# A change to a kernel

A Trainium2 kernel in raw Bass. Each change is traced through the code before it is run; then its result is given, and at the end why.

## The inputs

From the reference program:

~~~python
kernel_name = 'mk_gnn_resnorm_d2_gnn_r32_b40e53'
~~~

The reference program's inputs, by name, type and shape:

~~~text
x: float32 [1250, 512]
src: int32 [20000]
dst: int32 [20000]
edge_attr_32: float32 [20000, 32]
edge_attr_4: float32 [20000, 4]
L0_gnn_W: float32 [512, 512]
L0_gnn_b: float32 [512]
L0_gnn_a: float32 [1024, 1]
L1_gnn_W_pre0: float32 [128, 128]
L1_gnn_b_pre0: float32 [128]
L1_gnn_W_pre1: float32 [128, 128]
L1_gnn_W_nd0: float32 [128, 128]
L1_gnn_b_nd0: float32 [128]
L1_gnn_W_nd1: float32 [128, 128]
L1_gnn_W_g1: float32 [256, 256]
L1_gnn_b_g1: float32 [256]
L1_gnn_W_g2: float32 [256, 256]
L1_gnn_b_g2: float32 [256]
L1_gnn_W_f1: float32 [32, 32]
L1_gnn_W_f2: float32 [32, 512]
L1_gnn_W_s1: float32 [384, 32]
L1_gnn_W_s2: float32 [32, 512]
L1_gnn_W_o0: float32 [128, 128]
L1_gnn_b_o0: float32 [128]
L1_gnn_W_o1: float32 [128, 128]
~~~

## The kernel

This version passes the check below. Parts that the changes do not touch are left out, as marked.

~~~python
import numpy as np
import concourse.bass as bass
from concourse import mybir
from contextlib import ExitStack
F32 = mybir.dt.float32
F32R = mybir.dt.float32r
I32 = mybir.dt.int32
ALU = mybir.AluOpType
ACT = mybir.ActivationFunctionType
AX = mybir.AxisListType
N, D, E = 1250, 512, 20000
MUL, HID, EA, SH = 128, 32, 32, 4
P = 128
NB = -(-N // P)
NPAD = NB * P
LASTN = N - (NB - 1) * P
EP = P
EC = -(-E // EP)
EPAD = EP * EC - E
GE = 2 * P
NT = (E + EPAD + NB * (P - 1)) // P
NG = -(-NT // 2)
NT = 2 * NG
MIX = NB // 2
FAST = NG - MIX
FILL = 22
ROW = EA + SH + 2
IL, JD = EA, EA + SH + 1
XT = D + 2
TC, ONE = D, D + 1
TW = D + 3 * MUL
R = 4
U = 8
assert U % R == 0
SLOPE = 0.1
EPS = 1e-5
NS = 16
ECP = -(-EC // (2 * NS)) * (2 * NS)
LASTC = NS - (ECP - EC)
assert NS * EA == 512 and ECP - EC < NS
def build(nc, x, src, dst, edge_rows, W, b, a, W_pre0, b_pre0, W_pre1, W_nd0, b_nd0, W_nd1, W_g1, b_g1,
          W_g2, b_g2, W_f1, W_f2, W_s1, W_s2, W_o0, b_o0, W_o1, out):
    ctx = ExitStack()
    with ctx:
        def sb(name, shape, dt=F32, scope=ctx):
            return scope.enter_context(nc.sbuf_tensor(name, shape, dt))
        def sem(name):
            return ctx.enter_context(nc.semaphore(name))
        def after(eng, s_, count):
            if not (isinstance(count, int) and count <= 0):
                eng.wait_ge(s_, count)
        slots_d = nc.dram_tensor("slots_d", [P * NT, ROW], F32, kind="Internal").ap()
        f_d = nc.dram_tensor("f_d", [NG * 2 * ROW, P], F32, kind="Internal").ap()
        xt_d = nc.dram_tensor("xt_d", [NPAD, XT], F32, kind="Internal").ap()
        tab_d = nc.dram_tensor("tab_d", [NPAD, TW], F32, kind="Internal").ap()
        ident = sb("ident", [P, P])
        below = sb("below", [P, P])
        ones = sb("ones", [P, P])
        iota_i = sb("iota_i", [P, P], I32)
        iota = sb("iota", [P, P])
# ... lines 61 to 85 left out
        ring = sb("ring", [P, max(R * 2 * TW, U * 2 * XT)])
        er = ring[0:EP, 0:ECP * ROW].rearrange("p (c w) -> p c w", w=ROW)
        xg = ring[:, 0:U * 2 * XT].rearrange("p (r k w) -> p r k w", r=U, k=2)
        xj = ring[:, 0:R * 2 * TW].rearrange("p (r k w) -> p r k w", r=R, k=2)
        ed = sb("ed", [P, U, 2, ROW])
# ... lines 91 to 143 left out
        ps = ctx.enter_context(nc.psum_tensor("ps", [P, 8, 512], F32))
# ... lines 145 to 166 left out
        def link(eng, ins):
            vn[0] += 1
            ins.then_inc(vc, 1)
            eng.wait_ge(vc, vn[0])
        staged = sem("staged")
        issue = sem("issue")
# ... lines 173 to 186 left out
        NBATCH = ECP // NS
# ... lines 188 to 204 left out
        NLOADS = 32
        loads = [0]
        with nc.Block() as block:
# ... lines 208 to 309 left out
                def embed(q):
                    v.wait_ge(xw_ready, q + 1)
                    after(v, xt_out, q * 16)
                    v.tensor_tensor(xrow[:, 0:D], ps[:, 0, :], b_bc[:, :], ALU.add)
                    v.tensor_scalar(xrow[:, TC:TC + 1], score[:, 1, bass.ds(q, 1)], 1.0, None, ALU.mult).then_inc(xt_ready, 1)
                batches(v, rows, attention, scores, embed)
            @block.gpsimd
            def _(g):
                g.memset(wf_diag, 0.0).then_inc(consts, 1)
                g.memset(xt[:, NB - 1, :], 0.0).then_inc(consts, 1)
                g.iota(iota_i[:, :], [[1, P]], base=0, channel_multiplier=0).then_inc(pool_c, 1)
                g.iota(pcol_i[:, :], [[0, 1]], base=0, channel_multiplier=1).then_inc(pool_c, 1)
                g.memset(ident[:, :], 0.0).then_inc(pool_c, 1)
                g.memset(ones[:, :], 1.0).then_inc(pool_c, 1)
                g.memset(fill[:, :, :], 0.0).then_inc(pool_c, 1)
                g.wait_ge(pool_c, 5)
                g.tensor_copy(iota[:, :], iota_i[:, :]).then_inc(pool_c, 1)
                g.tensor_copy(pcol[:, :], pcol_i[:, :]).then_inc(pool_c, 1)
                g.affine_select(out=ident[:, :], in_=ident[:, :], compare_op=ALU.not_equal, fill=1.0, base=0,
                                pattern=[[-1, P]], channel_multiplier=1).then_inc(pool_c, 1)
                g.affine_select(out=below[:, :], in_=ones[:, :], compare_op=ALU.is_gt, fill=0.0, base=0,
                                pattern=[[1, P]], channel_multiplier=-1).then_inc(pool_c, 1)
                g.memset(fill[:, :, IL], -1.0).then_inc(fill_ready, 1)
                g.memset(half[:, :], 0.5).then_inc(pool_c, 1)
                g.memset(er[:, EC:ECP, :], 0.0)
                g.memset(rowpos[:, EC:ECP], 0)
                g.memset(loc_i[:, EC:ECP], 0)
                g.memset(si[:, 1, EC:ECP], 0).then_inc(tails, 1)
                g.memset(epsc[:, :], EPS).then_inc(pool_c, 1)
                g.memset(ones10[:, :], 1.0).then_inc(pool_c, 1)
                g.memset(acc[:, :, :], 0.0).then_inc(pool_c, 1)
                g.wait_ge(pool_c, 13)
                g.affine_select(out=acc[:, NB - 1, D:D + 1], in_=acc[:, NB - 1, D:D + 1], compare_op=ALU.is_gt, fill=1.0,
                                base=LASTN, pattern=[[0, 1]], channel_multiplier=-1).then_inc(pool_c, 1)
                g.wait_ge(filled, 16 * -(-NT // FILL))
                def scatter(b, h, columns):
                    g.wait_ge(staged, b + 1)
                    g.sem_inc(issue, 1)
                    for k in range(columns):
                        g.indirect_dma_start(slots_d[:, :], bass.IndirectOffsetOnAxis(ap=stage_pos[:, h, k:k + 1], axis=0),
                                             stage[:, h, k, :], None).then_inc(scattered[h], 16)
                with g.Fori(0, NBATCH // 2 - 1) as i:
                    for h in range(2):
                        scatter(i * 2 + h, h, NS)
                scatter(NBATCH - 2, 0, NS)
                scatter(NBATCH - 1, 1, LASTC)
                for h in range(2):
                    g.wait_ge(scattered[h], 16 * (EC - LASTC + NS) // 2 if h == 0 else 16 * ((EC - LASTC - NS) // 2 + LASTC))
            @block.scalar
            def _(act):
# ... lines 360 to 383 left out
                def attention():
                    def load(dst_, src_):
                        loads[0] += 1
                        act.dma_start(dst_, src_).then_inc(in_w, 16)
# ... lines 388 to 403 left out
                    act.wait_ge(wabc_ready, 1)
                    act.activation(wa_bc[:, :, :], ps[:, 0:2, :], ACT.Copy).then_inc(wabc_ready, 1)
                def scores():
                    act.wait_ge(sbc_ready, 1)
                    act.activation(s_bc[:, :, :].rearrange("p b n -> p (b n)"),
                                   ps[:, 2:5, :].rearrange("p b n -> p (b n)")[:, 0:NB * P], ACT.Copy).then_inc(sbc_ready, 1)
                def embed(q):
                    after(act, xs_turned, q)
                    act.sem_inc(issue_a, 1)
                    act.activation(xs, xt[:, bass.ds(q, 1), :].rearrange("p b n -> p (b n)"), ACT.Copy).then_inc(xs_ready, 1)
                    act.wait_ge(xs_turned, q + 1)
                    after(act, xw_ready, q)
                    act.activation(xsT, ps[:, 7, :], ACT.Copy).then_inc(xsT_ready, 1)
                batches(act, hidden_f, attention, scores, embed)
            @block.tensor
            def _(pe):
                pe.wait_ge(pool_c, 14)
                pe.wait_ge(rowtot_ready, 1)
                pe.matmul(ps[:, 3, 0:NB], ones[0:EP, :], rowtot[:, :], start=True, stop=True)
                pe.matmul(ps[0:EP, 4, 0:NB], below[0:EP, 0:EP], rowtot[:, :], start=True, stop=True).then_inc(base_ready, 1)
                pe.wait_ge(in_f, 64)
                def hidden_f(b, h):
                    pe.wait_ge(att_ready, b + 1)
                    after(pe, attT_ready, b)
                    for q in range(4):
                        mm = pe.transpose(ps[:, 5, EP * q:EP * q + EP], att[:, P * q:P * q + P], ident[0:EP, 0:EP])
                    mm.then_inc(att_turned, 1)
                    pe.wait_ge(attT_ready, b + 1)
                    after(pe, hf_used, b)
                    for q in range(4):
                        mm = pe.matmul(ps[0:EP, 6, P * q:P * q + P], attT[:, EP * q:EP * q + EP], wf_diag, start=True, stop=True)
                    mm.then_inc(hf_ready, 1)
                def attention():
                    pe.wait_ge(wa_ready, 1)
                    for h in range(2):
                        for c in range(4):
                            mm = pe.matmul(ps[:, h, P * c:P * c + P], wa[:, c, h:h + 1].to_broadcast([P, P]), ident[:, :],
                                           start=True, stop=True)
                    mm.then_inc(wabc_ready, 1)
                def scores():
                    pe.wait_ge(score_ready, 1)
                    for q in range(NB):
                        mm = pe.matmul(ps[:, 2 + q // 4, P * (q % 4):P * (q % 4) + P],
                                       score[:, 0, q:q + 1].to_broadcast([P, P]), ident[:, :], start=True, stop=True)
                    mm.then_inc(sbc_ready, 1)
                def embed(q):
                    pe.wait_ge(xs_ready, q + 1)
                    after(pe, xsT_ready, q)
                    for c in range(4):
                        mm = pe.transpose(ps[:, 7, P * c:P * c + P], xs[:, P * c:P * c + P], ident[:, :])
                    mm.then_inc(xs_turned, 1)
                    pe.wait_ge(xsT_ready, q + 1)
                    pe.wait_ge(wabc_ready, 2)
                    after(pe, xt_ready, q)
                    for c in range(4):
                        mm = pe.matmul(ps[:, 0, :], xsT[:, P * c:P * c + P], W_sb[:, c, :], start=(c == 0), stop=(c == 3))
                    mm.then_inc(xw_ready, 1)
                batches(pe, hidden_f, attention, scores, embed)
            @block.sync
            def _(sp):
                si_cols = slice(0, EC)
                sp.dma_start(si[:, 0, si_cols], src.rearrange("(p c) -> p c", p=EP)).then_inc(in_e, 16)
                sp.dma_start(si[:, 1, si_cols], dst.rearrange("(p c) -> p c", p=EP)).then_inc(in_d, 16)
                rows = edge_rows.rearrange("(p c) w -> p c w", p=EP)
                sp.dma_start(er[:, 0:2 * NS, :], rows[:, 0:2 * NS, :]).then_inc(in_er[0], 16)
                sp.wait_ge(fill_ready, 1)
                sd = slots_d.rearrange("(p t) w -> p t w", p=P)
                for c in range(0, NT, FILL):
                    sp.dma_start(sd[:, c:min(c + FILL, NT), :], fill[:, 0:min(FILL, NT - c), :]).then_inc(filled, 16)
                sp.dma_start(er[:, 2 * NS:EC, :], rows[:, 2 * NS:EC, :]).then_inc(in_er[1], 16)
                sp.dma_start(W_sb[:, :, :], W.rearrange("(c p) n -> p c n", p=P)).then_inc(in_a, 16)
                sp.dma_start(a_bc[:, :, :].rearrange("p c n -> p (c n)"), a.rearrange("n o -> (o n)").partition_broadcast(P)).then_inc(in_a, 16)
                sp.dma_start(b_bc[:, :], b.partition_broadcast(P)).then_inc(in_a, 16)
                sp.wait_ge(consts, 2)
                sp.dma_start(xt[:, 0:NB - 1, :], x[0:(NB - 1) * P, :].rearrange("(b p) n -> p b n", p=P)).then_inc(in_x, 16)
                sp.dma_start(xt[0:LASTN, NB - 1, :], x[(NB - 1) * P:N, :]).then_inc(in_x, 16)
                with sp.Fori(0, NB) as q:
                    sp.wait_ge(xt_ready, q + 1)
                    sp.dma_start(xt_d[bass.ds(q * P, P), :], xrow).then_inc(xt_out, 16)
                sp.wait_ge(xt_out, 16 * NB)
# ... lines 484 to 499 left out
        z_done = sem("z_done")
        zl_done = sem("zl_done")
        e_done = sem("e_done")
        a_done = sem("a_done")
        row_done = sem("row_done")
        acc_done = sem("acc_done")
        issue1 = sem("issue1")
        ft_turned = sem("ft_turned")
        ft_ready = sem("ft_ready")
        ft_out = [sem(f"ft_out{c}") for c in range(U)]
        psFT = ps[0:2 * ROW, 4, 0:P]
        def pipelined(eng, *stages, count=NG, turn=U, ring=R):
            last = max(lag for lag, _ in stages)
            turns = (min(count, FAST) - max(last, turn)) // turn
            peel = min(count, FAST) - turns * turn
            def written_out(lo, hi):
                for i in range(lo, hi):
                    for lag, step in stages:
                        if 0 <= i - lag < count:
                            step(i - lag, (i - lag) % turn, (i - lag) // ring + 1)
            written_out(0, peel)
            with eng.Fori(0, turns) as j:
                for i in range(turn):
                    for lag, step in stages:
                        g0 = peel + i - lag
                        step(j * turn + g0, g0 % turn, j * (turn // ring) + (g0 // ring + 1))
            written_out(peel + turns * turn, count + last)
        def mixed(g):
            return isinstance(g, int) and g >= FAST
        def upto(g):
            return 2 * g + 2 - FAST if mixed(g) else g + 1
        def blocks(eng, g):
            table, at, n = (tblk, 2 * (g - FAST), 2) if mixed(g) else (gblk, g, 1)
            return [eng.value_load(table[0:1, bass.ds(at + k, 1)], min_val=0, max_val=NB - 1) for k in range(n)]
        def pairs(eng, *stages):
            pipelined(eng, *((lag, lambda q, c, n, step=step: step(q)) for lag, step in stages), count=NB // 2, turn=1, ring=1)
        def first(g, m):
            return isinstance(g, int) and g < m
        with nc.Block() as block:
            @block.sync
            def _(sp):
                def load(g, c, n):
                    if not first(g, U):
                        sp.wait_ge(a_done, g - (U - 1))
                        sp.wait_ge(ft_turned, g - (U - 1))
                    sp.dma_start(ed[:, c, :, :], sd2[:, bass.ds(g * 2, 2), :]).then_inc(ed_in[c], 16)
                def keep_turned(g, c, n):
                    sp.wait_ge(ft_ready, g + 1)
                    sp.dma_start(f_d[bass.ds(g * (2 * ROW), 2 * ROW), :], ft[:, c, :]).then_inc(ft_out[c], 16)
                pipelined(sp, (0, load), (U - 1, keep_turned), ring=U)
                for c in range(U):
                    sp.wait_ge(ft_out[c], -(-(NG - c) // U) * 16)
            @block.gpsimd
            def _(gp):
                def gather(g, c, n):
                    if not first(g, U):
                        gp.wait_ge(row_done, g - (U - 1))
                        gp.sem_inc(issue1, 1)
                    gp.wait_ge(ed_in[c], n * 16)
                    gp.sem_inc(issue1, 1)
                    for k in range(2):
                        gp.indirect_dma_start(xg[:, c, k, :], None, xt_d[:, :],
                                              bass.IndirectOffsetOnAxis(ap=ed[:, c, k, JD:JD + 1].bitcast(I32), axis=0))\
                          .then_inc(xg_in[c], 16)
                pipelined(gp, (0, gather), ring=U)
            @block.vector
            def _(v):
                def source_scores(g, c, n):
                    r = c % R
                    v.wait_ge(ed_in[c], n * 16)
                    v.wait_ge(srow_ready, g + 1)
                    for k in range(2):
                        ins = v.scalar_tensor_tensor(junk2[:, k, :], iota[:, :], ed[:, c, k, IL:IL + 1], srow[:, r, k if mixed(g) else 0, :],
                                                     ALU.is_equal, ALU.mult, accum_out=sv[:, r, k:k + 1])
                    ins.then_inc(s_done, 1)
                def add_target(g, c, n):
                    r = c % R
                    v.wait_ge(s_done, g + 1)
                    v.wait_ge(xg_in[c], n * 32)
                    v.tensor_tensor(z[:, r, :], sv[:, r, :], xg[:, c, :, TC], ALU.add).then_inc(z_done, 1)
                def leaky(g, c, n):
                    r = c % R
                    v.wait_ge(z_done, g + 1)
                    v.scalar_tensor_tensor(zl[:, r, :], z[:, r, :], SLOPE, z[:, r, :], ALU.mult, ALU.max).then_inc(zl_done, 1)
                def weighted_rows(g, c, n):
                    r = c % R
                    v.wait_ge(e_done, g + 1)
                    for k in range(2):
                        ins = v.tensor_scalar(aw[:, r, k, :], iota[:, :], ed[:, c, k, IL:IL + 1], ev[:, r, k:k + 1],
                                              ALU.is_equal, ALU.mult)
                    ins.then_inc(a_done, 1)
                def accumulate(g, c, n):
                    for k, blk_r in enumerate(blocks(v, g)):
                        done = upto(g - 1) + k
                        u = done % 2 if mixed(g) else c % 2
                        v.wait_ge(row_done, done + 1)
                        if not first(g, 1):
                            v.wait_ge(acc_done, done)
                        dst_ = acc[:, bass.ds(blk_r, 1), :].rearrange("p b n -> p (b n)")
                        v.tensor_tensor(dst_, dst_, ps[:, 2 * u:2 * u + 2, :].rearrange("p b n -> p (b n)")[:, 0:D + 1],
                                        ALU.add).then_inc(acc_done, 1)
                pipelined(v, (0, source_scores), (1, weighted_rows), (0, add_target), (2, accumulate), (0, leaky), ring=U)
            @block.scalar
            def _(act):
                def exponential(g, c, n):
                    r = c % R
                    act.wait_ge(zl_done, g + 1)
                    act.activation(ev[:, r, :], zl[:, r, :], ACT.Exp).then_inc(e_done, 1)
                def block_scores(g, c, n):
                    r = c % R
                    after(act, s_done, g - (R - 1))
                    for k, blk_r in enumerate(blocks(act, g)):
                        ins = act.activation(srow[:, r, k, :], s_bc[:, bass.ds(blk_r, 1), :].rearrange("p b n -> p (b n)"), ACT.Copy)
                    ins.then_inc(srow_ready, 1)
                def turned_out(g, c, n):
                    act.wait_ge(ft_turned, g + 1)
                    if not first(g, U):
                        act.wait_ge(ft_out[c], n * 16 - 16)
                    act.activation(ft[:, c, :], psFT, ACT.Copy).then_inc(ft_ready, 1)
                pipelined(act, (0, block_scores), (1, exponential), (1, turned_out), ring=U)
            @block.tensor
            def _(pe):
                def row_sums(g, c, n):
                    r = c % R
                    alone = mixed(g)
                    pe.wait_ge(a_done, g + 1)
                    for k in range(2):
                        done = upto(g - 1) + (k if alone else 0)
                        u = done % 2 if alone else c % 2
                        if not first(g, 2) and (alone or k == 0):
                            pe.wait_ge(acc_done, done - 1)
                        pe.matmul(ps[:, 2 * u, :], aw[:, r, k, :], xg[:, c, k, 0:D], start=(alone or k == 0), stop=(alone or k == 1))
                        mm = pe.matmul(ps[:, 2 * u + 1, 0:1], aw[:, r, k, :], xg[:, c, k, ONE:ONE + 1],
                                       start=(alone or k == 0), stop=(alone or k == 1))
                        if alone or k == 1:
                            mm.then_inc(row_done, 1)
                def turn_features(g, c, n):
                    pe.wait_ge(ed_in[c], n * 16)
                    after(pe, ft_ready, g)
                    pe.transpose(psFT, ed[:, c, :, :].rearrange("p k w -> p (k w)"), ident[:, :]).then_inc(ft_turned, 1)
                pipelined(pe, (0, turn_features), (0, row_sums), ring=U)
        sweep1.close()
# ... lines 642 to 688 left out
        with nc.Block() as block:
            @block.vector
            def _(v):
# ... lines 692 to 729 left out
                def keep_p1(q):
                    two = bass.ds(q * 2, 2)
                    v.wait_ge(pre_ready, q + 1)
                    v.tensor_scalar(p1h[:, two, :], psP1, 1.0, None, ALU.mult).then_inc(p1_split, 1)
                    v.wait_ge(p1_split, q + 1)
                    v.tensor_tensor(p1l[:, two, :], psP1, p1h[:, two, :].bitcast(F32), ALU.subtract).then_inc(p1_kept, 1)
                def gated(q):
                    v.wait_ge(gT_ready, q + 1)
                    after(v, xn_ready, q)
                    v.tensor_tensor(xgT[:, :, :], xT[:, 1:4, :], gT[:, 1, :].unsqueeze(1).to_broadcast([P, 3, GE]), ALU.mult).then_inc(xg_ready, 1)
                def table_row(q):
# ... lines 741 to 744 left out
                    v.tensor_copy(tabrow[:, :, P:D], psN[:, :, P:D])
                    v.tensor_tensor(tabrow[:, :, 0:P], psN[:, :, 0:P], bnd_bc[:, :].unsqueeze(1).to_broadcast([P, 2, P]), ALU.add).then_inc(row_ready, 1)
                pairs(v, (1, squares), (2, table_row), (1, keep_p1), (0, residual), (0, norm), (1, gated))
            @block.scalar
            def _(act):
                def deviation(q):
                    act.wait_ge(mv_ready, q + 1)
                    act.activation(sd_[:, :], mv[:, :, 1], ACT.Sqrt, bias=epsc[:, 0:1]).then_inc(sd_ready, 1)
                def x_out(q):
                    act.wait_ge(xtr_ready, q + 1)
                    after(act, xg_ready, q)
                    act.activation(xT[:, :, :], psX, ACT.Copy).then_inc(xT_ready, 1)
                def lengths(q):
                    act.wait_ge(sq_ready, q * 3 + 3)
                    act.activation(n1T[:, :], sq[:, 0, :], ACT.Sqrt, scale=1.0 / 3.0).then_inc(n1_ready, 1)
                def p0_out(q):
                    act.wait_ge(pre_ready, q + 1)
                    act.activation(p0T[:, :], psP0[:, 0:GE], ACT.Identity, bias=bpre[:, 0:1]).then_inc(p0T_ready, 1)
                def p1_out(q):
                    act.wait_ge(p1_kept, q + 1)
                    after(act, tab_out, q * 16)
                    act.activation(tabrow[:, :, D:TW], psP1, ACT.Copy).then_inc(p1_copied, 1)
                def gate_hidden(q):
                    act.wait_ge(u_ready, q + 1)
                    for h in range(2):
                        ins = act.activation(hT[:, h, :], psG[:, GE * h:GE * h + GE], ACT.Silu, bias=bg1[:, h:h + 1])
                    ins.then_inc(hT_ready, 1)
                def part_out(q):
                    act.wait_ge(part_ready, q + 1)
                    act.activation(P0[:, bass.ds(q * 2, 2), :], psP0[:, GE:GE + 2 * HID].rearrange("p (k n) -> p k n", k=2), ACT.Copy).then_inc(P0_ready, 1)
                def gate_out(q):
                    act.wait_ge(g_ready, q + 1)
                    for h in range(2):
                        ins = act.activation(gT[:, h, :], psG[:, GE * h:GE * h + GE], ACT.Identity, bias=bg2[:, h:h + 1])
                    ins.then_inc(gT_ready, 1)
                def keep_self(q):
                    act.wait_ge(self_turned, q + 1)
                    act.activation(acc[:, bass.ds(q * 2, 2), 0:D].rearrange("p k (c n) -> p c k n", n=P),
                                   psX.rearrange("p a b -> p (a b)").rearrange("p (c k n) -> p c k n", c=4, k=2), ACT.Copy).then_inc(self_ready, 1)
                pairs(act, (1, lengths), (1, p0_out), (1, gate_hidden), (2, keep_self), (0, deviation), (1, part_out),
                      (1, gate_out), (0, x_out), (1, p1_out))
# ... lines 786 to 841 left out
            def _(sp):
                def row_out(q):
                    sp.wait_ge(row_ready, q + 1)
                    sp.dma_start(tab_d[bass.ds(q * GE, GE), :].rearrange("(k p) w -> p k w", p=P), tabrow[:, :, :]).then_inc(tab_out, 16)
                pairs(sp, (0, row_out))
                sp.wait_ge(tab_out, 16 * (NB // 2))
            @block.gpsimd
            def _(gp):
                def keep_x1(q):
                    gp.wait_ge(x1_ready, q + 1)
                    gp.tensor_copy(x1[:, bass.ds(q * 2, 2), :], x1c[:, :, :]).then_inc(x1_copied, 1)
                pairs(gp, (0, keep_x1))
        nodes.close()
        sweep2 = ExitStack()
        ilb = sb("ilb", [P, U, GE], scope=sweep2)
        hcat = sb("hcat", [P, U, P], scope=sweep2)
        s0b = sb("s0b", [P, U, P], scope=sweep2)
        hs0 = sb("hs0", [P, 2, P], scope=sweep2)
        oh = sb("oh", [P, 2, 2, P], scope=sweep2)
        ohs = sb("ohs", [P, 2, 2, SH - 1, P], scope=sweep2)
        ohT = sb("ohT", [P, 2, GE], F32R, scope=sweep2)
        P0c = sb("P0c", [P, 2, 2, HID], scope=sweep2)
        prod = sb("prod", [P, 2, 3 * MUL], scope=sweep2)
        ipT = sb("ipT", [P, GE], scope=sweep2)
        lx = sb("lx", [2 * HID, P], scope=sweep2)
        S_sb = sb("S_sb", [P, 2, D], scope=sweep2)
        dot = sb("dot", [P, 2, 2, 3, P], scope=sweep2)
        mm_sb = sb("mm_sb", [P, 2, 2, D + P], scope=sweep2)
        ed2 = [sem(f"ed2_{c}") for c in range(U)]
        xj_in = [sem(f"xj_in{c}") for c in range(U)]
        issue2 = sem("issue2")
        oh_ready = sem("oh_ready")
        ohT_ready = sem("ohT_ready")
        oh_sh_ready = sem("oh_sh_ready")
        pi_ready = sem("pi_ready")
        prod_ready = sem("prod_ready")
        ip_ready = sem("ip_ready")
        ipT_ready = sem("ipT_ready")
        p0c_ready = sem("p0c_ready")
# ... lines 881 to 888 left out
        dot_add = sem("dot_add")
        w_done = sem("w_done")
        hs_ready = sem("hs_ready")
        t_done = sem("t_done")
        dot_ready = sem("dot_ready")
        msg_ready = sem("msg_ready")
        sum_ready = sem("sum_ready")
        acc2_done = sem("acc2_done")
        psB, psI, psH = ps[:, 0:2, 0:3 * MUL], ps[:, 2, 0:GE], ps[0:2 * HID, 2, GE:GE + P]
        psS, psF, psA = ps[:, 3:5, :], ps[:, 5:7, :], ps[:, 7, :]
        with nc.Block() as block:
            @block.sync
            def _(sp):
                def load(g, c, n):
                    if not first(g, U):
                        sp.wait_ge(f_ready, g - (U - 1))
                        sp.wait_ge(oh_sh_ready, g - (U - 1))
                        sp.wait_ge(dot_mul, g - (U - 1))
                    sp.dma_start(ed[:, c, :, :], sd2[:, bass.ds(g * 2, 2), :]).then_inc(ed2[c], 16)
                    turned = f_d[bass.ds(g * (2 * ROW), 2 * ROW), :].rearrange("(k w) e -> k w e", k=2)
                    sp.dma_start(ilb[:, c, :].rearrange("p (k e) -> p k e", k=2), turned[:, IL, :].partition_broadcast(P)).then_inc(ed2[c], 16)
                    sp.dma_start(hcat[2 * HID:P, c, :], turned[:, 0:EA, :]).then_inc(ed2[c], 16)
                    sp.dma_start(s0b[2 * HID:P, c, :], turned[:, IL + 1, :].unsqueeze(1).to_broadcast([2, EA, P])).then_inc(ed2[c], 16)
                pipelined(sp, (0, load), ring=U)
            @block.gpsimd
            def _(gp):
                def gather(g, c, n):
                    r = c % R
                    gp.wait_ge(ed2[c], n * 64)
                    gp.sem_inc(issue2, 1)
                    if not first(g, R):
                        gp.wait_ge(msg_ready, g - (R - 1))
                        gp.sem_inc(issue2, 1)
                    for k in range(2):
                        gp.indirect_dma_start(xj[:, r, k, :], None, tab_d[:, :],
                                              bass.IndirectOffsetOnAxis(ap=ed[:, c, k, JD:JD + 1].bitcast(I32), axis=0))\
                          .then_inc(xj_in[c], 16)
                def dots(g, c, n):
                    r, u = c % R, c % 2
                    gp.wait_ge(xj_in[c], n * 32)
                    after(gp, oh_ready, g)
                    after(gp, msg_ready, g - 1)
                    gp.tensor_tensor(dot[:, u, :, :, :], xj[:, r, :, P:D].rearrange("p k (m n) -> p k m n", m=3),
                                     ed[:, c, :, IL + 2:IL + 5].unsqueeze(3).to_broadcast([P, 2, 3, P]), ALU.mult).then_inc(dot_mul, 1)
                    gp.wait_ge(dot_mul, g + 1)
                    gp.tensor_tensor(dot[:, u, :, 0, :], dot[:, u, :, 0, :], dot[:, u, :, 1, :], ALU.add).then_inc(dot_add, 1)
                    gp.wait_ge(dot_add, g + 1)
                    gp.tensor_tensor(dot[:, u, :, 0, :], dot[:, u, :, 0, :], dot[:, u, :, 2, :], ALU.add).then_inc(dot_ready, 1)
                pipelined(gp, (2, dots), (0, gather), ring=U)
            @block.tensor
            def _(pe):
                def inner(g, c, n):
                    pe.wait_ge(prod_ready, g + 1)
                    after(pe, sp_done, g)
                    after(pe, ipT_ready, g)
                    for k in range(2):
                        for m in range(3):
                            mm = pe.matmul(psI[:, P * k:P * k + P], prod[:, k, P * m:P * m + P], ident[:, :], is_transpose=True,
                                           start=(m == 0), stop=(m == 2))
                    mm.then_inc(ip_ready, 1)
                def sums(k):
                    def step(g, c, n):
                        u = c % 2
                        alone = mixed(g)
                        if k == 0:
                            pe.wait_ge(msg_ready, g + 1)
                            pe.wait_ge(oh_sh_ready, g + 1)
                        if alone or k == 0:
                            after(pe, acc2_done, upto(g - 1) + k)
                        for m in range(4):
                            pe.matmul(psA[:, P * m:P * m + P], mm_sb[:, u, k, P * m:P * m + P], oh[:, u, k, :],
                                      start=((alone or k == 0) and m == 0), stop=False)
                        mm = pe.matmul(psA[:, P:D], mm_sb[:, u, k, D:D + P], ohs[:, u, k, :, :].rearrange("p m n -> p (m n)"),
                                       start=False, stop=(alone or k == 1))
                        if alone or k == 1:
                            mm.then_inc(sum_ready, 1)
                    return step
                def hidden(g, c, n):
                    u = c % 2
                    pe.wait_ge(ipT_ready, g + 1)
# ... lines 969 to 975 left out
                def sources(g, c, n):
                    u = c % 2
                    of = blocks(pe, g)
                    pe.wait_ge(ohT_ready, g + 1)
                    after(pe, prod_ready, g)
                    for k in range(2):
# ... lines 982 to 986 left out
                def factors(g, c, n):
                    pe.wait_ge(ed2[c], n * 64)
                    pe.wait_ge(sp_done, g + 1)
                    pe.wait_ge(hs_ready, g + 1)
# ... lines 991 to 1000 left out
                        rows = slice(HID * q, HID * q + HID)
                        mm = pe.matmul(psF[:, q - 2, 2 * P:D], hcat[rows, c, :], w2[rows, 2 * P:D], start=True, stop=True)
                    mm.then_inc(f_ready, 1)
                pipelined(pe, (2, inner), (4, sums(0)), (2, hidden), (4, sums(1)), (1, sources), (2, factors), ring=U)
            @block.scalar
            def _(act):
                def scaled_rows(*which):
                    def step(g, c, n):
                        u = c % 2
                        act.wait_ge(oh_ready, g + 1)
                        after(act, sum_ready, upto(g - 2))
                        for k, m in which:
                            ins = act.activation(ohs[:, u, k, m - 1, :], oh[:, u, k, :], ACT.Copy, scale=ed[:, c, k, IL + 1 + m:IL + 2 + m])
                        if which[-1] == (1, 3):
                            ins.then_inc(oh_sh_ready, 1)
                    return step
                def inner_out(g, c, n):
                    act.wait_ge(ip_ready, g + 1)
                    after(act, hid_ready, g)
                    act.activation(ipT[:, :], psI, ACT.Copy).then_inc(ipT_ready, 1)
                def log_part(g, c, n):
                    act.wait_ge(hid_ready, g + 1)
                    after(act, sp_done, g)
                    act.activation(lx[:, :], psH, ACT.Abs).then_inc(abs_done, 1)
                    act.wait_ge(abs_done, g + 1)
                    act.activation(lx[:, :], lx[:, :], ACT.Exp, scale=-1.0).then_inc(exp_done, 1)
                    act.wait_ge(exp_done, g + 1)
                    act.activation(lx[:, :], lx[:, :], ACT.Ln, scale=0.5, bias=half[0:2 * HID, 0:1]).then_inc(ln_done, 1)
                def node_part(g, c, n):
                    u = c % 2
                    after(act, hid_ready, g - 1)
                    for k, blk_r in enumerate(blocks(act, g)):
                        ins = act.activation(P0c[:, u, k, :], P0[:, bass.ds(blk_r, 1), :].rearrange("p b n -> p (b n)"), ACT.Copy)
                    ins.then_inc(p0c_ready, 1)
                def factor_out(g, c, n):
                    act.wait_ge(f_ready, g + 1)
                    after(act, w_done, g)
                    for k in range(2):
                        ins = act.activation(S_sb[:, k, :], psS[:, k, :], ACT.Copy)
                    ins.then_inc(s_copied, 1)
                act.preload_act_table_set("natural_log_exp_and_others")
                pipelined(act, (3, factor_out), (2, inner_out), (3, scaled_rows((0, 1), (0, 2))), (1, node_part), (2, log_part),
                          (3, scaled_rows((0, 3), (1, 1), (1, 2), (1, 3))), ring=U)
            @block.vector
            def _(v):
                def products(g, c, n):
                    r = c % R
                    v.wait_ge(xj_in[c], n * 32)
                    v.wait_ge(pi_ready, g + 1)
                    after(v, ip_ready, g)
                    v.tensor_tensor(prod[:, :, :], psB, xj[:, r, :, D:TW], ALU.mult).then_inc(prod_ready, 1)
                def softplus(g, c, n):
                    v.wait_ge(ln_done, g + 1)
                    v.scalar_tensor_tensor(hcat[0:2 * HID, c, :], psH, 0.0, lx[:, :], ALU.max, ALU.add).then_inc(sp_done, 1)
                def weights(g, c, n):
                    v.wait_ge(s_copied, g + 1)
                    v.tensor_tensor(psF, S_sb[:, :, :], psF, ALU.mult).then_inc(w_done, 1)
                def messages(g, c, n):
                    r, u = c % R, c % 2
                    v.wait_ge(w_done, g + 1)
                    after(v, sum_ready, upto(g - 2))
                    v.tensor_tensor(mm_sb[:, u, :, :].rearrange("p k (s n) -> p k s n", n=P)[:, :, 0:5:4, :],
                                    psF.rearrange("p k (s n) -> p k s n", n=P)[:, :, 0:3:2, :],
                                    xj[:, r, :, 0:P].unsqueeze(2).to_broadcast([P, 2, 2, P]), ALU.mult)
                    v.wait_ge(dot_ready, g + 1)
                    v.tensor_tensor(psF[:, :, 3 * P:D], psF[:, :, 3 * P:D], dot[:, u, :, 0, :], ALU.mult).then_inc(t_done, 1)
                    v.tensor_tensor(mm_sb[:, u, :, P:D].rearrange("p k (m n) -> p k m n", m=3),
                                    psF[:, :, P:2 * P].unsqueeze(2).to_broadcast([P, 2, 3, P]),
                                    xj[:, r, :, P:D].rearrange("p k (m n) -> p k m n", m=3), ALU.mult)
                    v.wait_ge(t_done, g + 1)
                    v.tensor_tensor(mm_sb[:, u, :, 0:P], psF[:, :, 3 * P:D], mm_sb[:, u, :, 0:P], ALU.add).then_inc(msg_ready, 1)
                def add_sums(g, k, blk_r):
                    done = upto(g - 1) + k
                    v.wait_ge(sum_ready, done + 1)
                    after(v, acc2_done, done)
                    dst_ = acc[:, bass.ds(blk_r, 1), 0:D].rearrange("p b n -> p (b n)")
                    v.tensor_tensor(dst_, dst_, psA, ALU.add).then_inc(acc2_done, 1)
                def accumulate(g, c, n):
                    add_sums(g, 1 if mixed(g) else 0, blocks(v, g)[-1])
                def accumulate_first(g, c, n):
                    if mixed(g):
                        add_sums(g, 0, blocks(v, g)[0])
                def one_hot(g, c, n):
                    u = c % 2
                    v.wait_ge(ed2[c], n * 64)
                    after(v, oh_sh_ready, g - 1)
                    after(v, sum_ready, upto(g - 2))
                    for k in range(2):
                        ins = v.tensor_scalar(oh[:, u, k, :], iota[:, :], ed[:, c, k, IL:IL + 1], None, ALU.is_equal)
                    ins.then_inc(oh_ready, 1)
                def scaled_features(g, c, n):
                    u = c % 2
                    v.wait_ge(ed2[c], n * 64)
                    after(v, f_ready, g - 1)
                    v.tensor_tensor(hs0[2 * HID:P, u, :], hcat[2 * HID:P, c, :], s0b[2 * HID:P, c, :], ALU.mult).then_inc(hs_ready, 1)
                def turned_one_hot(g, c, n):
                    u = c % 2
                    v.wait_ge(ed2[c], n * 64)
                    after(v, hid_ready, g - 1)
                    v.tensor_scalar(ohT[:, u, :], ilb[:, c, :], pcol[:, 0:1], None, ALU.is_equal).then_inc(ohT_ready, 1)
                pipelined(v, (2, scaled_features), (3, one_hot), (3, weights), (4, accumulate_first), (3, messages), (2, softplus), (0, turned_one_hot), (4, accumulate),
                          (1, products), ring=U)
        sweep2.close()
        hb = sb("hb2", [P, 2, D])
        stats = sb("stats2", [P, 2, 6])
        mv = sb("mv2", [P, 2, 2])
        sd_ = sb("sd2_", [P, 2])
# ... lines 1108 to 1119 left out
        with nc.Block() as block:
            @block.vector
            def _(v):
                def residuals(q):
                    two = bass.ds(q * 2, 2)
                    after(v, orow_ready, q)
                    v.scalar_tensor_tensor(hb[:, :, 0:P], x1[:, two, 0:P], 2.0, bo_bc[:, :].unsqueeze(1).to_broadcast([P, 2, P]),
                                           ALU.mult, ALU.add)
                    v.tensor_scalar(hb[:, :, P:D], x1[:, two, P:D], 2.0, None, ALU.mult).then_inc(ores_ready, 1)
                def add_layer(q):
                    v.wait_ge(ores_ready, q + 1)
                    v.wait_ge(ow_ready, q + 1)
                    v.tensor_tensor(hb[:, :, 0:P], hb[:, :, 0:P], psO[:, :, 0:P], ALU.add)
                    for k in range(2):
                        rows = hb[:, k, P:D].rearrange("p (n m) -> p n m", m=3)
                        ins = v.tensor_tensor(rows, rows, psO[:, k, P:D].rearrange("p (m n) -> p n m", m=3), ALU.add)
                    ins.then_inc(oh_done, 1)
                    v.wait_ge(oh_done, q + 1)
                    v.sem_inc(issue3, 1)
                    for k in range(2):
                        ins = v.bn_stats(stats[:, k, :], hb[:, k, :])
                    ins.then_inc(ostats_ready, 1)
                    v.wait_ge(ostats_ready, q + 1)
                    v.sem_inc(issue3, 1)
                    for k in range(2):
                        ins = v.bn_aggr(mv[:, k, :], stats[:, k, :])
                    ins.then_inc(omv_ready, 1)
                def norm(q):
                    v.wait_ge(osd_ready, q + 1)
                    v.reciprocal(rstd[:, :], sd_[:, :]).then_inc(orstd_ready, 1)
                    v.wait_ge(orstd_ready, q + 1)
                    after(v, out_done, q * 16)
                    for k in range(2):
                        ins = v.tensor_scalar(outrow[:, k, :], hb[:, k, :], mv[:, k, 0:1], rstd[:, k:k + 1], ALU.subtract, ALU.mult)
                    ins.then_inc(orow_ready, 1)
                pairs(v, (0, residuals), (0, add_layer), (0, norm))
            @block.scalar
            def _(act):
                def deviation(q):
                    act.wait_ge(omv_ready, q + 1)
                    act.activation(sd_[:, :], mv[:, :, 1], ACT.Sqrt, bias=epsc[:, 0:1]).then_inc(osd_ready, 1)
                act.preload_act_table_set("sqrt_and_others")
                pairs(act, (0, deviation))
            @block.tensor
            def _(pe):
                def layer(q):
                    after(pe, oh_done, q)
                    for k in range(2):
                        for c in range(4):
                            mm = pe.matmul(psO[:, k, P * c:P * c + P],
                                           acc[:, q * 2 + k, P * c:P * c + P],
                                           (wo1 if c else wo0)[:, :], start=True, stop=True)
                    mm.then_inc(ow_ready, 1)
                for q in range(NB // 2):
                    layer(q)
            @block.sync
            def _(sp):
                def row_out(q):
                    sp.wait_ge(orow_ready, q + 1)
                    sp.dma_start(out[bass.ds(q * GE, GE), :].rearrange("(k p) w -> p k w", p=P), outrow[:, :, :]).then_inc(out_done, 16)
                pairs(sp, (0, row_out))
                sp.wait_ge(out_done, 16 * (NB // 2))
def kernel(x, src, dst, edge_attr_32, edge_attr_4, L0_gnn_W, L0_gnn_b, L0_gnn_a, L1_gnn_W_pre0, L1_gnn_b_pre0,
# ... lines 1183 to 1199 left out
    args = [nc.dram_tensor(n, v.shape, mybir.dt.from_np(v.dtype), kind="ExternalInput").ap() for n, v in arrays.items()]
    o = nc.dram_tensor("out", [NPAD, D], F32, kind="ExternalOutput").ap()
# ... lines 1202 to 1205 left out
~~~

## The check

Each version is built for the chip and then run in the instruction-level simulator with its race detector on. The run must end, and the outputs must be finite and agree with the reference within bounds. A version can fail by a data race, a semaphore race, a deadlock, NaN or inf, wrong values, a read of memory that it has not written, or a refusal by the build. The simulator fills memory that was never written with NaN and refuses most reads of bytes that still belong to an earlier tile.

## Change 1, to the kernel above

~~~diff
--- before.py
+++ after.py
@@ -503,7 +503,6 @@
         a_done = sem("a_done")
         row_done = sem("row_done")
         acc_done = sem("acc_done")
-        issue1 = sem("issue1")
         ft_turned = sem("ft_turned")
         ft_ready = sem("ft_ready")
         ft_out = [sem(f"ft_out{c}") for c in range(U)]
@@ -554,9 +553,9 @@
                 def gather(g, c, n):
                     if not first(g, U):
                         gp.wait_ge(row_done, g - (U - 1))
-                        gp.sem_inc(issue1, 1)
+                        gp.sem_inc(issue, 1)
                     gp.wait_ge(ed_in[c], n * 16)
-                    gp.sem_inc(issue1, 1)
+                    gp.sem_inc(issue, 1)
                     for k in range(2):
                         gp.indirect_dma_start(xg[:, c, k, :], None, xt_d[:, :],
                                               bass.IndirectOffsetOnAxis(ap=ed[:, c, k, JD:JD + 1].bitcast(I32), axis=0))\
@@ -858,7 +857,9 @@
         s0b = sb("s0b", [P, U, P], scope=sweep2)
         hs0 = sb("hs0", [P, 2, P], scope=sweep2)
         oh = sb("oh", [P, 2, 2, P], scope=sweep2)
-        ohs = sb("ohs", [P, 2, 2, SH - 1, P], scope=sweep2)
+        away = sb("away", [P, 2, P], scope=sweep2)
+        ohs = sb("ohs", [P, 2, SH - 1, P], scope=sweep2)
+        scaled = sb("scaled", [P, SH - 1, P], scope=sweep2)
         ohT = sb("ohT", [P, 2, GE], F32R, scope=sweep2)
         P0c = sb("P0c", [P, 2, 2, HID], scope=sweep2)
         prod = sb("prod", [P, 2, 3 * MUL], scope=sweep2)
@@ -869,8 +870,8 @@
         mm_sb = sb("mm_sb", [P, 2, 2, D + P], scope=sweep2)
         ed2 = [sem(f"ed2_{c}") for c in range(U)]
         xj_in = [sem(f"xj_in{c}") for c in range(U)]
-        issue2 = sem("issue2")
         oh_ready = sem("oh_ready")
+        away_ready = sem("away_ready")
         ohT_ready = sem("ohT_ready")
         oh_sh_ready = sem("oh_sh_ready")
         pi_ready = sem("pi_ready")
@@ -892,6 +893,9 @@
         t_done = sem("t_done")
         dot_ready = sem("dot_ready")
         msg_ready = sem("msg_ready")
+        x0_ready = sem("x0_ready")
+        scaled_ready = sem("scaled_ready")
+        scaled_added = sem("scaled_added")
         sum_ready = sem("sum_ready")
         acc2_done = sem("acc2_done")
         psB, psI, psH = ps[:, 0:2, 0:3 * MUL], ps[:, 2, 0:GE], ps[0:2 * HID, 2, GE:GE + P]
@@ -915,10 +919,10 @@
                 def gather(g, c, n):
                     r = c % R
                     gp.wait_ge(ed2[c], n * 64)
-                    gp.sem_inc(issue2, 1)
+                    gp.sem_inc(issue, 1)
                     if not first(g, R):
                         gp.wait_ge(msg_ready, g - (R - 1))
-                        gp.sem_inc(issue2, 1)
+                        gp.sem_inc(issue, 1)
                     for k in range(2):
                         gp.indirect_dma_start(xj[:, r, k, :], None, tab_d[:, :],
                                               bass.IndirectOffsetOnAxis(ap=ed[:, c, k, JD:JD + 1].bitcast(I32), axis=0))\
@@ -926,7 +930,7 @@
                 def dots(g, c, n):
                     r, u = c % R, c % 2
                     gp.wait_ge(xj_in[c], n * 32)
-                    after(gp, oh_ready, g)
+                    gp.wait_ge(ohT_ready, min(g + 3, NG) if isinstance(g, int) else g + 3)
                     after(gp, msg_ready, g - 1)
                     gp.tensor_tensor(dot[:, u, :, :, :], xj[:, r, :, P:D].rearrange("p k (m n) -> p k m n", m=3),
                                      ed[:, c, :, IL + 2:IL + 5].unsqueeze(3).to_broadcast([P, 2, 3, P]), ALU.mult).then_inc(dot_mul, 1)
@@ -934,7 +938,7 @@
                     gp.tensor_tensor(dot[:, u, :, 0, :], dot[:, u, :, 0, :], dot[:, u, :, 1, :], ALU.add).then_inc(dot_add, 1)
                     gp.wait_ge(dot_add, g + 1)
                     gp.tensor_tensor(dot[:, u, :, 0, :], dot[:, u, :, 0, :], dot[:, u, :, 2, :], ALU.add).then_inc(dot_ready, 1)
-                pipelined(gp, (2, dots), (0, gather), ring=U)
+                pipelined(gp, (0, gather), (2, dots), ring=U)
             @block.tensor
             def _(pe):
                 def inner(g, c, n):
@@ -955,11 +959,14 @@
                             pe.wait_ge(oh_sh_ready, g + 1)
                         if alone or k == 0:
                             after(pe, acc2_done, upto(g - 1) + k)
+                        if k == 1:
+                            pe.wait_ge(scaled_added, g + 1)
                         for m in range(4):
-                            pe.matmul(psA[:, P * m:P * m + P], mm_sb[:, u, k, P * m:P * m + P], oh[:, u, k, :],
-                                      start=((alone or k == 0) and m == 0), stop=False)
-                        mm = pe.matmul(psA[:, P:D], mm_sb[:, u, k, D:D + P], ohs[:, u, k, :, :].rearrange("p m n -> p (m n)"),
-                                       start=False, stop=(alone or k == 1))
+                            mm = pe.matmul(psA[:, P * m:P * m + P], mm_sb[:, u, k, P * m:P * m + P], oh[:, u, k, :],
+                                           start=((alone or k == 0) and m == 0), stop=(k == 1 and m == 3))
+                        if k == 0:
+                            mm = pe.matmul(psA[:, P:D], mm_sb[:, u, k, D:D + P], ohs[:, u, :, :].rearrange("p m n -> p (m n)"),
+                                           start=False, stop=alone)
                         if alone or k == 1:
                             mm.then_inc(sum_ready, 1)
                     return step
@@ -1004,16 +1011,32 @@
                 pipelined(pe, (2, inner), (4, sums(0)), (2, hidden), (4, sums(1)), (1, sources), (2, factors), ring=U)
             @block.scalar
             def _(act):
+                def one_hot(g, c, n):
+                    u = c % 2
+                    act.wait_ge(ed2[c], n * 64)
+                    after(act, sum_ready, upto(g - 2))
+                    for k in range(2):
+                        ins = act.activation(away[:, k, :], iota[:, :], ACT.Abs, scale=-1.0, bias=ed[:, c, k, IL:IL + 1])
+                    ins.then_inc(away_ready, 1)
+                    act.wait_ge(away_ready, g + 1)
+                    act.activation(oh[:, u, :, :], away[:, :, :], ACT.Relu, scale=-1.0, bias=ones[:, 0:1]).then_inc(oh_ready, 1)
                 def scaled_rows(*which):
                     def step(g, c, n):
                         u = c % 2
                         act.wait_ge(oh_ready, g + 1)
                         after(act, sum_ready, upto(g - 2))
                         for k, m in which:
-                            ins = act.activation(ohs[:, u, k, m - 1, :], oh[:, u, k, :], ACT.Copy, scale=ed[:, c, k, IL + 1 + m:IL + 2 + m])
-                        if which[-1] == (1, 3):
+                            ins = act.activation(ohs[:, u, m - 1, :], oh[:, u, k, :], ACT.Copy, scale=ed[:, c, k, IL + 1 + m:IL + 2 + m])
+                        if which[-1] == (0, 3):
                             ins.then_inc(oh_sh_ready, 1)
                     return step
+                def scaled_messages(g, c, n):
+                    u = c % 2
+                    act.wait_ge(x0_ready, g + 1)
+                    after(act, scaled_added, g)
+                    for m in range(3):
+                        ins = act.activation(scaled[:, m, :], mm_sb[:, u, 1, D:D + P], ACT.Copy, scale=ed[:, c, 1, IL + 2 + m:IL + 3 + m])
+                    ins.then_inc(scaled_ready, 1)
                 def inner_out(g, c, n):
                     act.wait_ge(ip_ready, g + 1)
                     after(act, hid_ready, g)
@@ -1039,8 +1062,8 @@
                         ins = act.activation(S_sb[:, k, :], psS[:, k, :], ACT.Copy)
                     ins.then_inc(s_copied, 1)
                 act.preload_act_table_set("natural_log_exp_and_others")
-                pipelined(act, (3, factor_out), (2, inner_out), (3, scaled_rows((0, 1), (0, 2))), (1, node_part), (2, log_part),
-                          (3, scaled_rows((0, 3), (1, 1), (1, 2), (1, 3))), ring=U)
+                pipelined(act, (3, factor_out), (2, inner_out), (3, one_hot), (3, scaled_rows((0, 1))), (2, log_part), (3, scaled_messages),
+                          (3, scaled_rows((0, 2), (0, 3))), (1, node_part), ring=U)
             @block.vector
             def _(v):
                 def products(g, c, n):
@@ -1061,7 +1084,7 @@
                     after(v, sum_ready, upto(g - 2))
                     v.tensor_tensor(mm_sb[:, u, :, :].rearrange("p k (s n) -> p k s n", n=P)[:, :, 0:5:4, :],
                                     psF.rearrange("p k (s n) -> p k s n", n=P)[:, :, 0:3:2, :],
-                                    xj[:, r, :, 0:P].unsqueeze(2).to_broadcast([P, 2, 2, P]), ALU.mult)
+                                    xj[:, r, :, 0:P].unsqueeze(2).to_broadcast([P, 2, 2, P]), ALU.mult).then_inc(x0_ready, 1)
                     v.wait_ge(dot_ready, g + 1)
                     v.tensor_tensor(psF[:, :, 3 * P:D], psF[:, :, 3 * P:D], dot[:, u, :, 0, :], ALU.mult).then_inc(t_done, 1)
                     v.tensor_tensor(mm_sb[:, u, :, P:D].rearrange("p k (m n) -> p k m n", m=3),
@@ -1069,6 +1092,12 @@
                                     xj[:, r, :, P:D].rearrange("p k (m n) -> p k m n", m=3), ALU.mult)
                     v.wait_ge(t_done, g + 1)
                     v.tensor_tensor(mm_sb[:, u, :, 0:P], psF[:, :, 3 * P:D], mm_sb[:, u, :, 0:P], ALU.add).then_inc(msg_ready, 1)
+                def add_scaled(g, c, n):
+                    u = c % 2
+                    v.wait_ge(scaled_ready, g + 1)
+                    v.wait_ge(msg_ready, g + 1)
+                    rows = mm_sb[:, u, 1, P:D].rearrange("p (m n) -> p m n", m=3)
+                    v.tensor_tensor(rows, scaled[:, :, :], rows, ALU.add).then_inc(scaled_added, 1)
                 def add_sums(g, k, blk_r):
                     done = upto(g - 1) + k
                     v.wait_ge(sum_ready, done + 1)
@@ -1080,14 +1109,6 @@
                 def accumulate_first(g, c, n):
                     if mixed(g):
                         add_sums(g, 0, blocks(v, g)[0])
-                def one_hot(g, c, n):
-                    u = c % 2
-                    v.wait_ge(ed2[c], n * 64)
-                    after(v, oh_sh_ready, g - 1)
-                    after(v, sum_ready, upto(g - 2))
-                    for k in range(2):
-                        ins = v.tensor_scalar(oh[:, u, k, :], iota[:, :], ed[:, c, k, IL:IL + 1], None, ALU.is_equal)
-                    ins.then_inc(oh_ready, 1)
                 def scaled_features(g, c, n):
                     u = c % 2
                     v.wait_ge(ed2[c], n * 64)
@@ -1098,7 +1119,7 @@
                     v.wait_ge(ed2[c], n * 64)
                     after(v, hid_ready, g - 1)
                     v.tensor_scalar(ohT[:, u, :], ilb[:, c, :], pcol[:, 0:1], None, ALU.is_equal).then_inc(ohT_ready, 1)
-                pipelined(v, (2, scaled_features), (3, one_hot), (3, weights), (4, accumulate_first), (3, messages), (2, softplus), (0, turned_one_hot), (4, accumulate),
+                pipelined(v, (2, scaled_features), (3, weights), (4, accumulate_first), (3, messages), (2, softplus), (0, turned_one_hot), (4, accumulate), (3, add_scaled),
                           (1, products), ring=U)
         sweep2.close()
         hb = sb("hb2", [P, 2, D])
~~~

### Trace

1. The hunks in order.
 - `issue1` and `issue2` go; both gathers increment `issue`.
 - `away` and `scaled` are added, and `ohs` loses its k axis.
 - New semaphores: `away_ready`, `x0_ready`, `scaled_ready`, `scaled_added`.
 - Pool `dots` waits on `ohT_ready` instead of `oh_ready` and now follows `gather`.
 - PE `sums` uses `ohs` only for k=0, and k=1 waits `scaled_added`.
 - Scalar gains `one_hot` and `scaled_messages`; `scaled_rows` shrinks and `node_part` moves last.
 - Vector `messages` increments `x0_ready`, `add_scaled` is added, and its `one_hot` goes.

2. Constants. EC = 157, EPAD = 96, NT = 21366//128 = 166, NG = 83, MIX = 5, FAST = 78. With turn 8, turns = 70//8 = 8 and peel = 14; the loop covers i = 14..77.

3. `issue`: can a wait be met by the wrong increment? Printed lines only increment it, always from the Pool engine, and no printed line waits on it. No semaphore race follows.

4. Space per partition: `ohs` goes from 6144 to 3072 B; `away` adds 1024 and `scaled` 1536. The net is -512 B. Semaphores grow by two (four in, two out). The Trainium skill gives 256 per core; the total cannot be formed because declarations are left out. This stays a small open risk.

5. Scalar `one_hot` values. `away` = |−iota + IL|. For IL = 5: column 5 gives 0, columns 4 and 6 give 1. `Relu(1 - away)` is then 1 at column 5 and 0 elsewhere. For filler, `fill[:, :, IL]` = -1, so `away` = 1..128 and every result is 0. All values are exact integers, equal to the old `is_equal`. `ones` has context lifetime, is memset to 1.0 and counted in `pool_c` in the first block; `iota` likewise. `bias` is a [P,1] SBUF operand, legal on ScalarE. Abs was already used here, and the activation page of the Trainium skill lists relu and abs among the cheap functions present in every table set.

6. Same-engine hazards in `one_hot`. The second activation reads `away` after `act.wait_ge(away_ready, g + 1)`; the increment is on the k=1 write, and k=0 precedes it on a strict FIFO engine. Does the next `one_hot` overwrite `away` too early? `scaled_rows(g)` waits `oh_ready >= g+1` on the same engine, so the reader has finished.

7. Reuse of `oh[:, u]`. At g=2, `upto(0)` = 1, so sums(0) is done. At g=79, `upto(77)` = 78. At g=80, `upto(78)` = 80, both halves of mixed group 78. PE reads of `oh` and `ohs` for g-2 are finished; `scaled_rows(g-2)` reads come before `oh_sh_ready`, which the sums waited on.

8. `scaled_rows((0, 1))` makes `which` = ((0,1),), one pair, so it unpacks properly. The second call ends in (0,3), matching `which[-1] == (0, 3)`. All three `ohs` blocks are written before `oh_sh_ready`; one increment per group.

9. Arithmetic of the k=1 path. The old term was X^T · (oh · sh_m), X being `mm_sb[..., D:D+P]`; sh_m is per edge, so (X · sh_m)^T · oh is the same. `scaled` block m uses column IL+2+m, m=0..2; old `ohs` block m-1 used IL+1+m, m=1..3: the same columns. `add_scaled` adds block m to `P + P*m`, which PE multiplies by `oh` into psA block m+1, where the old wide product landed. Only rounding order differs.

10. Is X written before it is read? In `messages`, slice `0:5:4` is s=0 and s=4, columns 0:128 and 512:640. `x0_ready` fires on that instruction. While Scalar reads 512:640, later Vector writes touch 128:512 and 0:128 only. Disjoint.

11. `add_scaled` waits `scaled_ready` and `msg_ready >= g+1`; the latter's increment is on the last message instruction, after the P:D write in the FIFO. Its in-place operands coincide element for element. `scaled` is reused only after `after(act, scaled_added, g)`. `mm_sb[u]` is rewritten at g+2 after sums(g), whose k=1 part waited `scaled_added`, hence after the Scalar read too.

12. PSUM flags. Ordinary group: k=0 m=0 starts and clears the bank bits, so m=1..3 overwrite clear columns and the `ohs` matmul accumulates. k=1 accumulates four blocks and stops at m=3. Mixed group: each k starts alone; k=0 ends with `ohs` and `stop=alone`, k=1 ends at m=3. `mm` is bound in every branch, so `sum_ready` increments once or twice as before. Vector reads psA only after that.

13. `ed[:, c]` reuse. `scaled_messages(g)` reads it without its own `ed2` wait; `one_hot(g)` earlier in the same Scalar iteration has waited. Reload of g+8 waits `oh_sh_ready >= g+1`, incremented after `scaled_messages(g)` on the FIFO. The gather's offset read is covered by `xj_in`, then `dot_mul`.

14. `dots` lost `oh_ready`: was it needed for memory? It touches `dot`, `xj` and `ed`; `xj_in` and `msg_ready >= g-1` (messages g-2 done) guard those. The `ohT_ready` wait is pacing. In the loop the largest dots index is 75, asking 78; the tail at 80, 81, 82 asks 83, 83, 83, and 83 is reached.

15. Deadlock through Pool. `dots(g)` needs `turned_one_hot(g+2)` at Vector iteration g+2; `messages(g)` sits at g+3. `gather(i)` before `dots(i-2)` needs messages(i-4), which needs dots(i-4), issued at Pool iteration i-2. No cycle.

16. Deadlock through Scalar, Vector and PE at iteration i.
 - `factor_out(i-3)` needs PE i-1.
 - `one_hot(i-3)` needs sums(i-5), PE i-1, which needs `add_scaled(i-5)`, Vector i-2.
 - `log_part(i-2)` needs hidden(i-2), behind sums0(i-4), met by iteration i-1.
 - `scaled_messages(i-3)` needs the first message instruction, behind weights(i-3), fed by `factor_out(i-3)` earlier in Scalar i.
 - Vector softplus(i-2) needs `log_part`, which precedes `scaled_messages`.
 - accumulate(i-4) needs sums1(i-4) and so add_scaled(i-4), Vector i-1.
 - add_scaled(i-3) needs `scaled_messages(i-3)`, already released.

 In mixed groups sums1 needs `accumulate_first`, which precedes `messages` and needs only sums0. Every edge points backward.

17. `node_part` moved last, still at lag 1. The printed part of `hidden(g)` is at lag 2, so its input comes one iteration earlier. Lines of `hidden`, `sources` and `factors` are partly left out. Even a need by sources(i-1) would close, since the steps ahead of `node_part` need hidden(i-2) at most, ahead of sources on PE.

18. Weighing. No printed line yields a fault. The riskiest new access is Scalar's read of `mm_sb[:, u, 1, D:D + P]` while Vector goes on writing that slot; `act.wait_ge(x0_ready, g + 1)` and disjoint columns close it. PE's read of the updated rows is closed by `pe.wait_ge(scaled_added, g + 1)`. The semaphore total and omitted lines remain. The forecast is a pass.

Verdict before the run: it passes the check (chance of passing: 82 in 100).

### Result

The version passed the check. It also gave the right result on a Trainium2 chip.

## Why change 1 passed

A near version failed with a data race:

~~~text
PsumBankConflict: PSUM bank conflict (core 0): Activation WRITE(ps) and the earlier PE WRITE(ps) both use PSUM bank 0, partitions 0-31, and nothing orders them: the earlier instruction is PE instruction #836 and engine Activation is only synchronized with PE instructions through #834.
Prior Instruction I-5299 :  PE Matmult out=[dt.float32@ps_set:[[4096, 128], [1, 384]]] in=[dt.float32r@p1l_set:R[PE_tmp_5297][[3840, 128], [1, 384]], dt.float32r@ohT_set:[[512, 128], [1, 128]]] start_tensor_calc=False stop_tensor_calc=True tile_size=(128, 128) tile_position=(0, 0) 
[cut]
~~~

From that version to this one:

~~~diff
--- before.py
+++ after.py
@@ -860,4 +860,5 @@
         away = sb("away", [P, 2, P], scope=sweep2)
         ohs = sb("ohs", [P, 2, SH - 1, P], scope=sweep2)
+        scaled = sb("scaled", [P, SH - 1, P], scope=sweep2)
         ohT = sb("ohT", [P, 2, GE], F32R, scope=sweep2)
         P0c = sb("P0c", [P, 2, 2, HID], scope=sweep2)
@@ -900,5 +901,4 @@
         psB, psI, psH = ps[:, 0:2, 0:3 * MUL], ps[:, 2, 0:GE], ps[0:2 * HID, 2, GE:GE + P]
         psS, psF, psA = ps[:, 3:5, :], ps[:, 5:7, :], ps[:, 7, :]
-        psT = ps[:, 0:3, 3 * P:D]
         with nc.Block() as block:
             @block.sync
@@ -1036,5 +1036,5 @@
                     after(act, scaled_added, g)
                     for m in range(3):
-                        ins = act.activation(psT[:, m, :], mm_sb[:, u, 1, D:D + P], ACT.Copy, scale=ed[:, c, 1, IL + 2 + m:IL + 3 + m])
+                        ins = act.activation(scaled[:, m, :], mm_sb[:, u, 1, D:D + P], ACT.Copy, scale=ed[:, c, 1, IL + 2 + m:IL + 3 + m])
                     ins.then_inc(scaled_ready, 1)
                 def inner_out(g, c, n):
@@ -1098,5 +1098,5 @@
                     v.wait_ge(msg_ready, g + 1)
                     rows = mm_sb[:, u, 1, P:D].rearrange("p (m n) -> p m n", m=3)
-                    v.tensor_tensor(rows, psT, rows, ALU.add).then_inc(scaled_added, 1)
+                    v.tensor_tensor(rows, scaled[:, :, :], rows, ALU.add).then_inc(scaled_added, 1)
                 def add_sums(g, k, blk_r):
                     done = upto(g - 1) + k
~~~

The easiest place to break was the home of the three scaled copies of the k=1 message. The passing version keeps them in SBUF: `scaled = sb("scaled", [P, SH - 1, P], scope=sweep2)`. The near version used `psT = ps[:, 0:3, 3 * P:D]`, columns 384 to 511 of PSUM banks 0 to 2. PE uses columns 0 to 383 of banks 0 and 1 as `psB`, and bank 2 as `psI` and `psH`.

The columns do not overlap, but the Trainium skill's PSUM page makes bank and 32-partition quadrant the unit to guard, so disjoint columns of one bank still collide. The message names an Activation write and a PE write in bank 0, partitions 0-31. The prior is PE instruction #836, a 384-column matmul of `p1l_set` and `ohT_set`, likely in `sources`; Activation was synchronized only through #834. The Activation instruction is not named in the printed part; it is likely `scaled_messages` with m=0. Its waits, `x0_ready` and `scaled_added`, do not cover the `sources` two groups later.

In SBUF that bank conflict cannot arise. The remaining hazards are closed: the x0 columns 0:128 and 512:640 are complete at `x0_ready`, later Vector writes avoid 512:640, `after(act, scaled_added, g)` protects the buffer, and PE waits with `pe.wait_ge(scaled_added, g + 1)`. The run on the chip also gave the right result.

The trace in hindsight. The forecast was right. Steps 10 and 11 decided it: Scalar reads `mm_sb` columns 512:640 while Vector writes only 0:512, and `scaled_added` guards both the buffer and PE's read. Recounted: 6144 to 3072 bytes for `ohs`, plus 1024 and 1536, gives -512; peel 14, eight turns; `upto(78)` = 80. The trace did not discuss why SBUF rather than PSUM mattered, the point the near run exposes. Step 17 rested partly on left-out lines of `hidden`, `sources` and `factors`, and step 4 left the semaphore total open; the pass settles both for this version.

To carry over. When a change adds a ScalarE or VectorE temporary beside matmul outputs, check whether it shares a PSUM bank and 32-partition quadrant with any PE write its waits do not order; disjoint columns do not help, while in an SBUF buffer that bank conflict cannot arise, though its own writes and reads still need their waits.
